# A change to a kernel

A Trainium2 kernel in raw Bass. Each change is traced through the code before it is run; then its result is given, and at the end why.

## The inputs

From the reference program:

~~~python
kernel_name = 'mk_seq_preln_d1_jaxref_r8_93c2b7'
_drawn_inputs = setup_inputs
def setup_inputs(seed: int=0):
    np.random.seed(seed)
    _w = jnp.asarray
    def _L0_attn_setup():
        import jax, jax.numpy as jnp
        import numpy as np
        B, T, D = (2, 256, 128)
        H, DH = (16, 64)
        BASE = 10000.0
        def _rotate_half(u):
            u1, u2 = (u[..., :u.shape[-1] // 2], u[..., u.shape[-1] // 2:])
            return jnp.concatenate((-u2, u1), axis=-1)
        def _rope_cos_sin(seq_len, dim, dtype):
            inv_freq = 1.0 / BASE ** (jnp.arange(0, dim, 2, dtype=jnp.float32) / dim)
            t = jnp.arange(seq_len, dtype=jnp.float32)
            freqs = jnp.einsum('i,j->ij', t, inv_freq)
            emb = jnp.concatenate((freqs, freqs), axis=-1)
            return (emb.astype(dtype), jnp.cos(emb).astype(dtype), jnp.sin(emb).astype(dtype))
        key = jax.random.key(seed)
        k1, k2, k3 = jax.random.split(key, 3)
        x = jax.random.normal(k1, (B, T, D), dtype=jnp.float32)
        qkv_w = jax.random.normal(k2, (3 * H * DH, D), dtype=jnp.float32) * np.sqrt(2.0 / (3 * H * DH))
        out_w = jax.random.normal(k3, (D, H * DH), dtype=jnp.float32) * np.sqrt(2.0 / D)
        return {'x': x, 'qkv_w': qkv_w, 'out_w': out_w}
    _L0_attn_in = _L0_attn_setup()
    def _L0_ffn_setup():
        import jax, jax.numpy as jnp
        import numpy as np
        CAPACITY_FACTOR = 1.25
        key = jax.random.key(seed)
        ks = jax.random.split(key, 6)
        B, S, H, E = (4, 512, 128, 8)
        scale = 1.0 / np.sqrt(H)
        return {'tokens': jax.random.normal(ks[0], (B, S, H), dtype=jnp.float32), 'gate_w': jax.random.normal(ks[1], (E, H), dtype=jnp.float32) * scale, 'w1': jax.random.normal(ks[2], (E, H, H), dtype=jnp.float32) * scale, 'b1': jax.random.normal(ks[3], (E, H), dtype=jnp.float32) * 0.01, 'w2': jax.random.normal(ks[4], (E, H, H), dtype=jnp.float32) * scale, 'b2': jax.random.normal(ks[5], (E, H), dtype=jnp.float32) * 0.01}
    _L0_ffn_in = _L0_ffn_setup()
    _d = {'L0_attn_x': _L0_attn_in['x'], 'L0_attn_qkv_w': _L0_attn_in['qkv_w'], 'L0_attn_out_w': _L0_attn_in['out_w'], 'L0_ffn_gate_w': _L0_ffn_in['gate_w'], 'L0_ffn_w1': _L0_ffn_in['w1'], 'L0_ffn_b1': _L0_ffn_in['b1'], 'L0_ffn_w2': _L0_ffn_in['w2'], 'L0_ffn_b2': _L0_ffn_in['b2']}
    _x0 = _d['L0_attn_x']
    _d['L0_attn_x'] = jax.random.normal(jax.random.fold_in(jax.random.key(seed), 1), (2, 1024, 128), dtype=_x0.dtype)
    del _x0
    return _d
def setup_inputs(seed=0):
    import zlib
    import numpy as np
    out = dict(_drawn_inputs(seed))
    spreads = {}
    factors = {}
    for name, (base, spread) in spreads.items():
        noise = np.random.default_rng([zlib.crc32(name.encode()), seed]).standard_normal(out[name].shape)
        drawn = base * np.exp(spread * noise) if base else spread * noise
        out[name] = jnp.asarray(drawn.astype(out[name].dtype))
    for name, factor in factors.items():
        out[name] = (out[name] * factor).astype(out[name].dtype)
    return out
~~~

## The kernel

This version passes the check below.

~~~python
from contextlib import ExitStack
import concourse.bass as bass
from concourse import mybir
F32 = mybir.dt.float32
F32R = mybir.dt.float32r
BF16 = mybir.dt.bfloat16
I32 = mybir.dt.int32
ALU = mybir.AluOpType
ACT = mybir.ActivationFunctionType
AX = mybir.AxisListType
P = 128
MASKED = -3.0e38
EPS = 1e-5
UNITS = [(0, 0), (0, 1), (1, 0), (1, 1)]
KT = [4, 8, 4, 8]
T_OF = [0, 4, 12, 16]
T_STEP = 24
LAG = 3
S_STEP = 16
SPREADS = 24
X_STEP = 4
J_STEP = 8
def step_order():
    events = [(u, ki) for u in range(4) for ki in range(KT[u])]
    extra = {
        (0, 0): [("J", 0)], (0, 1): [("J", 1)], (0, 2): [("J", 2)], (0, 3): [("Y", 1, 3), ("J", 3)],
        (1, 0): [("J", 4)], (1, 1): [("J", 5)], (1, 2): [("J", 6)], (1, 3): [("J", 7)],
        (1, 4): [("Y", 0, 0)], (1, 5): [("X", 0)], (1, 6): [("X", 1)],
        (2, 1): [("X", 2)], (2, 2): [("X", 3)], (2, 3): [("Y", 0, 1)],
        (3, 3): [("Y", 0, 2)],
    }
    order = []
    for n, (u, ki) in enumerate(events):
        order.append(("T", u, ki))
        order.append(("PV", 1 if n < LAG else 0, *events[n - LAG]))
        ahead = 1 if u == 3 else 0
        if UNITS[u][1] == 1:
            if ki < 4:
                order.append(("S", ahead, (u + 1) % 4, ki))
            if ki == 7:
                order.append(("S", ahead, (u + 2) % 4, 0))
        elif ki < 3:
            order.append(("S", 0, u + 1, ki + 1))
        order += extra.get((u, ki), [])
    return order
def exp_later(order):
    out = []
    held = [("S", 0, 1, 0)]
    for item in order:
        if item[0] == "S" and item[3] < 3:
            held.append(item)
            continue
        out.append(item)
        if item[0] == "T":
            out += held
            held = []
    return out
ORDER = step_order()
ACT_ORDER = exp_later(ORDER)
RING = 3
SHARED = [i for i in ORDER if i[0] in ("T", "J", "X", "Y")]
BANK = {item: n % RING for n, item in enumerate(SHARED)}
def bank_before(item, first, last):
    n, back = SHARED.index(item), 0
    while True:
        n -= 1
        if n < 0:
            if first:
                return None
            n, back = len(SHARED) - 1, 1
        was = SHARED[n]
        absent = (first and was[0] == "Y" and was[1] == 1) or (last and not back and was[0] in ("J", "X"))
        if BANK[was] == BANK[item] and not absent:
            return was, back
def attention_moe_kernel(nc, x, qkv_wT, out_wT, gate_wT, w1T, b1T, w2T, b2, cos, sin, ident_in, mask_in, lower_in, out):
    N, D = x.shape
    TILES = N // P
    B = 2
    QT = TILES // B
    E = gate_wT.shape[1]
    CAP = int(1.25 * N / E)
    PAIRS = qkv_wT.shape[1] // 384
    HEADS = 2 * PAIRS
    STEPS = 2 * PAIRS
    x_v = x.rearrange("(t p) d -> p t d", p=P)
    out_v = out.rearrange("(t p) d -> p t d", p=P)
    with ExitStack() as ctx:
        def sb(name, shape, dt=F32):
            return ctx.enter_context(nc.sbuf_tensor(name, shape, dt))
        def ps(name, shape, dt=F32):
            return ctx.enter_context(nc.psum_tensor(name, shape, dt))
        def sem(name):
            return ctx.enter_context(nc.semaphore(name))
        y = sb("y", [P, TILES, D])
        w_qkv = sb("w_qkv", [P, PAIRS * 384])
        w_out = sb("w_out", [P, HEADS, D])
        w_gate = sb("w_gate", [P, E])
        cos_s = sb("cos_s", [P, QT, 64])
        sin_s = sb("sin_s", [P, QT, 64])
        ident = sb("ident", [P, P])
        mask_f = sb("mask_f", [P, P])
        mask = sb("mask", [P, P], BF16)
        ident_b = sb("ident_b", [P, P], BF16)
        lower = sb("lower", [P, E, E])
        ones = sb("ones", [P, P])
        stats = sb("stats", [P, TILES, 6])
        mean_var = sb("mean_var", [P, TILES, 2])
        ve = sb("ve", [P, TILES])
        sd = sb("sd", [P, TILES])
        r0 = sb("r0", [P, TILES])
        r1 = sb("r1", [P, TILES])
        rstd = sb("rstd", [P, TILES])
        xnT = sb("xnT", [P, N])
        qkv = sb("qkv", [P, QT, 384])
        roped = sb("roped", [P, QT, 256])
        rope_sin = sb("rope_sin", [P, 4, 256])
        qk_pair = sb("qk_pair", [P, 2, 2, 512], F32R)
        q_st = sb("q_st", [P, 2, 2, 1024], F32R)
        k_hi = sb("k_hi", [P, 2, 2, 1024], F32R)
        k_lo = sb("k_lo", [P, 2, 2, 1024], F32R)
        v_st = sb("v_st", [P, 2, QT, 2, P], F32R)
        p0 = sb("p0", [P, 1280])
        p1 = sb("p1", [P, 3328])
        pt_hi0 = sb("pt_hi0", [P, 1408], F32R)
        pt_lo0 = sb("pt_lo0", [P, 1408], F32R)
        pt_hi1 = sb("pt_hi1", [P, 3456], F32R)
        pt_lo1 = sb("pt_lo1", [P, 3456], F32R)
        neg_max = sb("neg_max", [P, S_STEP])
        row_sum = sb("row_sum", [P, 4, 4])
        inv_sum = sb("inv_sum", [P, 4, 4])
        o_t = sb("o_t", [P, 2, 512])
        xn = roped[:, :, :].rearrange("p t (a d) -> p (t a) d", a=2)
        s_ps = ps("s_ps", [P, 2, 1024])
        o_ps = ps("o_ps", [P, 512])
        ring_ps = ps("ring_ps", [P, RING, 512])
        m_ps = ring_ps[:, 0, :]
        load_x = sem("load_x")
        load_c = sem("load_c")
        load_w = sem("load_w")
        load_o = sem("load_o")
        const_ready = sem("const_ready")
        ln_step = sem("ln_step")
        sd_ready = sem("sd_ready")
        xn_ready = sem("xn_ready")
        xn_turned = sem("xn_turned")
        xnT_ready = sem("xnT_ready")
        proj_done = sem("proj_done")
        qkv_ready = sem("qkv_ready")
        rope_part = sem("rope_part")
        rope_ready = sem("rope_ready")
        turned = sem("turned")
        qk_hi_ready = sem("qk_hi_ready")
        qk_ready = sem("qk_ready")
        spread = sem("spread")
        v_hi_ready = sem("v_hi_ready")
        v_ready = sem("v_ready")
        scores_ready = sem("scores_ready")
        max_ready = sem("max_ready")
        probs_ready = sem("probs_ready")
        pt_ready = sem("pt_ready")
        pt_hi_ready = sem("pt_hi_ready")
        pt_split = sem("pt_split")
        pv_done = sem("pv_done")
        o_ready = sem("o_ready")
        y_done = sem("y_done")
        inv_ready = sem("inv_ready")
        y_added = sem("y_added")
        gate_done = sem("gate_done")
        gate_step = sem("gate_step")
        gate_exp = sem("gate_exp")
        gate_shift = sem("gate_shift")
        count_part = sem("count_part")
        count_done = sem("count_done")
        flag_ready = sem("flag_ready")
        stored = sem("stored")
        fw_load = sem("fw_load")
        f_h = sem("f_h")
        f_z = sem("f_z")
        f_e = sem("f_e")
        f_act = sem("f_act")
        f_step = sem("f_step")
        f_y = sem("f_y")
        f_we = sem("f_we")
        f_add = sem("f_add")
        f_end = sem("f_end")
        lg = p0[:, 0:128].rearrange("p (t e) -> p t e", e=E)
        ex = p0[:, 128:256].rearrange("p (t e) -> p t e", e=E)
        pr = p0[:, 256:384].rearrange("p (t e) -> p t e", e=E)
        sel = p0[:, 384:512].rearrange("p (t e) -> p t e", e=E)
        wt = p0[:, 512:640].rearrange("p (t e) -> p t e", e=E)
        g_max = p0[:, 640:656]
        g_sum = p0[:, 656:672]
        g_inv = p0[:, 672:688]
        cnt = p0[:, 688:696]
        keep = p0[:, 696:704]
        any_kept = p0[:, 704:705]
        we = p0[:, 720:736]
        b1c = p0[:, 740:741]
        b2r = p0[0:1, 768:896]
        gt = p1[:, 0:1024].rearrange("p (t e j) -> p t e j", e=E, j=E)
        eq = p1[:, 1024:2048].rearrange("p (t e j) -> p t e j", e=E, j=E)
        z_s = p1[:, 2048:2560]
        e_s = p1[:, 2560:3072]
        w1_s = qkv[:, 0, 0:128]
        w2_s = qkv[:, 0, 128:256]
        hs = o_t[:, 0, :]
        flag = sb("flag", [P, 1], I32)
        def p_off(c, j):
            return sum((4 * c + i + 1) * P for i in range(j))
        def pt_cols(c, ki):
            start = 0
            for k in range(ki + 1):
                first = max(0, k - 4 * c)
                pad = 1 if first == 3 else 0
                width = (4 - first + pad) * P
                if k == ki:
                    return start, width, (first - pad) * P, pad * P
                start += width
        probs = [p0, p1]
        pt_hi = [pt_hi0, pt_hi1]
        pt_lo = [pt_lo0, pt_lo1]
        block = ctx.enter_context(nc.Block())
        def bank(item):
            return ring_ps[:, BANK[item], :]
        def s_cols(u, j):
            wide = UNITS[u][1] == 1
            return s_ps[:, j % 2, :] if wide else s_ps[:, j % 2, 512 * (j // 2):512 * (j // 2) + 512]
        def at(per_step, p, b, i):
            return p * (2 * per_step) + (b * per_step + i)
        def run(eng, step):
            for b in range(B):
                step(0, b, b == 0, False)
            with eng.Fori(1, PAIRS - 1) as p:
                for b in range(B):
                    step(p, b, False, False)
            for b in range(B):
                step(PAIRS - 1, b, False, b == 1)
        def skipped(item, first, last):
            back = item[0] in ("PV", "Y") and item[1] == 1
            ahead = item[0] in ("J", "X") or (item[0] == "S" and item[1] == 1)
            return (first and back) or (last and ahead)
        @block.sync
        def _(sp):
            sp.dma_start(y[:, 0:QT, :], x_v[:, 0:QT, :]).then_inc(load_x, 16)
            sp.dma_start(y[:, QT:TILES, :], x_v[:, QT:TILES, :]).then_inc(load_x, 16)
            sp.dma_start(ident[:, :], ident_in).then_inc(load_c, 16)
            sp.dma_start(w_qkv[:, :], qkv_wT).then_inc(load_w, 16)
            sp.dma_start(cos_s[:, :, :], cos).then_inc(load_c, 16)
            sp.dma_start(sin_s[:, :, :], sin).then_inc(load_c, 16)
            sp.dma_start(mask_f[:, :], mask_in).then_inc(load_c, 16)
            sp.dma_start(lower[:, :, :], lower_in).then_inc(load_c, 16)
            sp.dma_start(w_out[0:64, :, :], out_wT).then_inc(load_o, 16)
            sp.dma_start(w_out[64:128, :, :], out_wT).then_inc(load_o, 16)
            sp.dma_start(w_gate[:, :], gate_wT).then_inc(load_o, 16)
            def spread_step(p, b):
                for hf in range(2):
                    cols = slice(512 * hf, 512 * hf + 512)
                    for k in range(2):
                        sp.wait_ge(qk_ready, at(X_STEP, p, b, 2 * hf + k + 1))
                        for h in range(2):
                            for part in range(2):
                                src = qk_pair[64 * h:64 * h + 64, k, part, :].bitcast(F32)
                                if k:
                                    dst = (k_lo if part else k_hi)[:, b, h, cols].bitcast(F32)
                                    sp.dma_start(dst[0:64, :], src).then_inc(spread, 16)
                                    sp.dma_start(dst[64:128, :], src).then_inc(spread, 16)
                                else:
                                    dst = q_st[64 * part:64 * part + 64, b, h, cols].bitcast(F32)
                                    sp.dma_start(dst, src).then_inc(spread, 16)
            for b in range(B):
                spread_step(0, b)
            with sp.Fori(1, PAIRS) as p:
                for b in range(B):
                    spread_step(p, b)
            sp.wait_ge(y_added, 4 * STEPS)
            sp.dma_start(out_v, y[:, :, :]).then_inc(stored, 16)
            sp.wait_ge(stored, 16)
            sp.wait_ge(flag_ready, 1)
            kept = sp.value_load(flag[0:1, 0:1], min_val=0, max_val=1)
            with sp.If(kept):
                def load_expert(e):
                    sp.dma_start(w1_s, w1T[bass.ds(e, 1)].rearrange("a h f -> (a h) f")).then_inc(fw_load, 16)
                    sp.dma_start(w2_s, w2T[bass.ds(e, 1)].rearrange("a f g -> (a f) g")).then_inc(fw_load, 16)
                    sp.dma_start(b1c, b1T[bass.ds(e, 1)].rearrange("a f o -> (a f) o")).then_inc(fw_load, 16)
                    sp.dma_start(b2r, b2[bass.ds(e, 1)]).then_inc(fw_load, 16)
                load_expert(0)
                with sp.Fori(1, E) as e:
                    sp.wait_ge(f_add, e * 4)
                    load_expert(e)
                sp.wait_ge(f_add, 4 * E)
                sp.dma_start(out_v, y[:, :, :]).then_inc(stored, 16)
                sp.wait_ge(stored, 32)
            sp.nop()
        @block.gpsimd
        def _(pool):
            def rope(p, b, first):
                for hf in range(2):
                    t0 = 4 * hf
                    src = qkv[:, t0:t0 + 4, 0:256].rearrange("p t (s d) -> p t s d", d=64)
                    dst = roped[:, t0:t0 + 4, :].rearrange("p t (s d) -> p t s d", d=64)
                    by_sin = rope_sin[:, :, :].rearrange("p t (s d) -> p t s d", d=64)
                    def table(tab, lo, n):
                        return tab[:, t0:t0 + 4, lo:lo + n].unsqueeze(2).to_broadcast([P, 4, 4, n])
                    pool.wait_ge(qkv_ready, at(J_STEP, p, b, 4 * hf + 4))
                    if first:
                        pool.wait_ge(load_c, 16 * 5)
                        pool.wait_ge(xn_turned, 4)
                    else:
                        pool.wait_ge(turned, at(X_STEP, p, b - 1, 2 * hf + 2))
                    pool.tensor_tensor(dst, src, table(cos_s, 0, 64), ALU.mult).then_inc(rope_part, 1)
                    if hf or not first:
                        pool.wait_ge(rope_ready, at(2, p, b, hf))
                    pool.tensor_tensor(by_sin[:, :, :, 0:32], src[:, :, :, 32:64], table(sin_s, 0, 32),
                                       ALU.mult).then_inc(rope_part, 1)
                    pool.tensor_tensor(by_sin[:, :, :, 32:64], src[:, :, :, 0:32], table(sin_s, 32, 32),
                                       ALU.mult).then_inc(rope_part, 1)
                    pool.wait_ge(rope_part, at(6, p, b, 3 * hf + 3))
                    pool.tensor_tensor(dst, dst, by_sin, ALU.add).then_inc(rope_ready, 1)
            def values(p, b, reused):
                v = qkv[:, :, 256:384].rearrange("p t (h d) -> p t h d", d=64)
                if reused:
                    pool.wait_ge(pv_done, at(4, p, b - 2, 4))
                dst = v_st[:, b, :, :, :]
                pool.tensor_tensor(dst[:, :, :, 0:64], v, ones[:, 0:1].unsqueeze(2).unsqueeze(3).to_broadcast(
                    [P, QT, 2, 64]), ALU.mult).then_inc(v_hi_ready, 1)
                pool.wait_ge(v_hi_ready, at(1, p, b, 1))
                pool.tensor_tensor(dst[:, :, :, 64:128], v, dst[:, :, :, 0:64], ALU.subtract).then_inc(v_ready, 1)
            pool.wait_ge(const_ready, 7)
            for b in range(B):
                rope(0, b, b == 0)
                values(0, b, False)
            with pool.Fori(1, PAIRS) as p:
                for b in range(B):
                    rope(p, b, False)
                    values(p, b, True)
        @block.scalar
        def _(act):
            def deviation(n):
                act.wait_ge(ln_step, n)
                nc.scalar.activation(sd[:, :], ve[:, :], ACT.Sqrt).then_inc(sd_ready, 1)
            def xn_copy(n0):
                for g in range(4):
                    act.wait_ge(xn_turned, n0 + g + 1)
                    nc.scalar.activation(xnT[:, 512 * g:512 * g + 512], ring_ps[:, g % 2, :],
                                         ACT.Copy).then_inc(xnT_ready, 1)
            def project(p, b, t, first):
                if t == 0 and not first:
                    act.wait_ge(rope_ready, at(2, p, b, 0))
                    act.wait_ge(v_ready, at(1, p, b, 0))
                act.wait_ge(proj_done, at(J_STEP, p, b, t + 1))
                nc.scalar.activation(qkv[:, t, :], bank(("J", t))[:, 0:384], ACT.Copy).then_inc(qkv_ready, 1)
            def high(p, b, xi, first):
                hf, k = xi // 2, xi % 2
                if not (first and hf == 0):
                    act.wait_ge(spread, 16 * at(SPREADS, p, b, hf * SPREADS // 2))
                act.wait_ge(turned, at(X_STEP, p, b, xi + 1))
                nc.scalar.activation(qk_pair[:, k, 0, :], bank(("X", xi)), ACT.Copy,
                                     scale=1.0 if k else 0.125).then_inc(qk_hi_ready, 1)
            def exps(p, b, u, j, early):
                c = UNITS[u][1]
                w = (4 * c + j + 1) * P
                if j == 0 and not early:
                    act.wait_ge(pt_ready, at(T_STEP, p, b, [-8, 0, 4, 12][u]))
                act.wait_ge(max_ready, at(S_STEP, p, b, 4 * u + j + 1))
                o = p_off(c, j)
                nc.scalar.activation(probs[c][:, o:o + w], s_cols(u, j)[:, 0:w], ACT.Exp,
                                     bias=neg_max[:, 4 * u + j:4 * u + j + 1],
                                     accum_out=row_sum[:, u, j:j + 1]).then_inc(probs_ready, 1)
            def step(p, b, first, last):
                start = first or (isinstance(p, int) and p == 0)
                pend = []
                for item in ACT_ORDER:
                    if skipped(item, first, last):
                        continue
                    if item[0] == "T":
                        _, u, ki = item
                        c = UNITS[u][1]
                        if ki == 0 and not (first and u < 2):
                            act.wait_ge(pv_done, at(4, p, b, u - 1))
                        act.wait_ge(pt_ready, at(T_STEP, p, b, T_OF[u] + ki + 1))
                        o, w, _, pad = pt_cols(c, ki)
                        nc.scalar.activation(pt_hi[c][:, o + pad:o + w], bank(item)[:, 0:w - pad],
                                             ACT.Copy).then_inc(pt_hi_ready, 1)
                    elif item[0] == "PV":
                        _, d, u, ki = item
                        if ki == KT[u] - 1:
                            if not (first and d == 0 and u < 2):
                                act.wait_ge(y_done, at(4, p, b - d, u - 1))
                            act.wait_ge(pv_done, at(4, p, b - d, u + 1))
                            nc.scalar.activation(o_t[:, u % 2, :], o_ps[:, :], ACT.Copy).then_inc(o_ready, 1)
                    elif item[0] == "S":
                        _, d, u, j = item
                        exps(p, b + d, u, j, first and d == 0 and u < 2)
                    elif item[0] == "J":
                        project(p, b + 1, item[1], False)
                    elif item[0] == "X":
                        high(p, b + 1, item[1], False)
            deviation(1)
            xn_copy(0)
            for t in range(QT):
                project(0, 0, t, True)
            for xi in range(X_STEP):
                high(0, 0, xi, True)
            for j in range(4):
                exps(0, 0, 0, j, True)
            run(act, step)
            act.wait_ge(y_done, 4 * STEPS - 2)
            act.wait_ge(pv_done, 4 * STEPS)
            nc.scalar.activation(o_t[:, 1, :], o_ps[:, :], ACT.Copy).then_inc(o_ready, 1)
            deviation(2)
            xn_copy(4)
            act.wait_ge(gate_shift, 1)
            nc.scalar.activation(ex, lg, ACT.Exp).then_inc(gate_exp, 1)
            act.wait_ge(flag_ready, 1)
            kept = act.value_load(flag[0:1, 0:1], min_val=0, max_val=1)
            with act.If(kept):
                with act.Fori(0, E) as e:
                    act.wait_ge(fw_load, e * 64 + 64)
                    for g in range(4):
                        act.wait_ge(f_h, e * 4 + (g + 1))
                        nc.scalar.activation(z_s, o_ps[:, :], ACT.Identity, bias=b1c).then_inc(f_z, 1)
                        act.wait_ge(f_z, e * 4 + (g + 1))
                        nc.scalar.activation(e_s, z_s, ACT.Exp, scale=-1.0).then_inc(f_e, 1)
            act.nop()
        @block.vector
        def _(dve):
            def layernorm(k):
                for t in range(TILES):
                    nc.vector.bn_stats(stats[:, t, :], y[:, t, :]).then_inc(gate_step, 1)
                dve.wait_ge(gate_step, link[0] + TILES)
                for t in range(TILES):
                    nc.vector.bn_aggr(mean_var[:, t, :], stats[:, t, :]).then_inc(gate_step, 1)
                dve.wait_ge(gate_step, link[0] + 2 * TILES)
                link[0] += 2 * TILES
                nc.vector.tensor_scalar(ve[:, :], mean_var[:, :, 1], EPS, None, ALU.add).then_inc(ln_step, 1)
                dve.wait_ge(sd_ready, k)
                after(nc.vector.reciprocal(r0[:, :], sd[:, :]))
                after(nc.vector.tensor_tensor(r1[:, :], r0[:, :], r0[:, :], ALU.mult))
                after(nc.vector.tensor_tensor(r1[:, :], r1[:, :], ve[:, :], ALU.mult))
                after(nc.vector.tensor_scalar(r1[:, :], r1[:, :], -0.5, 1.5, ALU.mult, ALU.add))
                after(nc.vector.tensor_tensor(rstd[:, :], r0[:, :], r1[:, :], ALU.mult))
                for t in range(TILES):
                    ins = nc.vector.tensor_scalar(xn[:, t, :], y[:, t, :], mean_var[:, t, 0:1], rstd[:, t:t + 1],
                                                  ALU.subtract, ALU.mult)
                    ins.then_inc(xn_ready, 1)
            link = [0]
            def after(ins):
                ins.then_inc(gate_step, 1)
                link[0] += 1
                dve.wait_ge(gate_step, link[0])
            def low(p, b, xi):
                k = xi % 2
                dve.wait_ge(qk_hi_ready, at(X_STEP, p, b, xi + 1))
                nc.vector.scalar_tensor_tensor(out=qk_pair[:, k, 1, :], in0=bank(("X", xi)),
                                               scalar=1.0 if k else 0.125, in1=qk_pair[:, k, 0, :],
                                               op0=ALU.mult, op1=ALU.subtract).then_inc(qk_ready, 1)
            def maxes(p, b, u, j):
                w = (4 * UNITS[u][1] + j + 1) * P
                dve.wait_ge(scores_ready, at(S_STEP, p, b, 4 * u + j + 1))
                nc.vector.tensor_reduce(neg_max[:, 4 * u + j:4 * u + j + 1], s_cols(u, j)[:, 0:w], AX.X, ALU.max,
                                        negate=True).then_inc(max_ready, 1)
            def add_y(p, b, u, item):
                c = UNITS[u][1]
                dve.wait_ge(probs_ready, at(S_STEP, p, b, 4 * u + 4))
                nc.vector.reciprocal(inv_sum[:, u, :], row_sum[:, u, :]).then_inc(inv_ready, 1)
                dve.wait_ge(inv_ready, at(4, p, b, u + 1))
                dve.wait_ge(y_done, at(4, p, b, u + 1))
                for j in range(4):
                    rows = y[:, QT * (b % 2) + 4 * c + j, :]
                    ins = nc.vector.scalar_tensor_tensor(out=rows, in0=bank(item)[:, j * P:(j + 1) * P],
                                                         scalar=inv_sum[:, u, j:j + 1], in1=rows,
                                                         op0=ALU.mult, op1=ALU.add)
                ins.then_inc(y_added, 1)
            def step(p, b, first, last):
                for item in ORDER:
                    if skipped(item, first, last):
                        continue
                    if item[0] == "T":
                        _, u, ki = item
                        c = UNITS[u][1]
                        o, w, _, pad = pt_cols(c, ki)
                        dve.wait_ge(pt_hi_ready, at(T_STEP, p, b, T_OF[u] + ki + 1))
                        nc.vector.tensor_tensor(pt_lo[c][:, o + pad:o + w], bank(item)[:, 0:w - pad],
                                                pt_hi[c][:, o + pad:o + w], ALU.subtract).then_inc(pt_split, 1)
                    elif item[0] == "S":
                        maxes(p, b + item[1], item[2], item[3])
                    elif item[0] == "Y":
                        if not (first and item[1] == 0 and item[2] == 0):
                            dve.wait_ge(y_added, at(4, p, b - item[1], item[2]))
                        add_y(p, b - item[1], item[2], item)
                    elif item[0] == "X":
                        low(p, b + 1, item[1])
            nc.vector.memset(ones[:, :], 1.0).then_inc(const_ready, 1)
            for t in (pt_hi0, pt_lo0, pt_hi1, pt_lo1):
                n = t.shape[1]
                nc.vector.memset(t[:, n - 256:n - 128].bitcast(F32), 0.0).then_inc(const_ready, 1)
            dve.wait_ge(load_c, 16 * 5)
            nc.vector.tensor_copy(mask[:, :], mask_f[:, :]).then_inc(const_ready, 1)
            nc.vector.tensor_copy(ident_b[:, :], ident[:, :]).then_inc(const_ready, 1)
            dve.wait_ge(load_x, 32)
            layernorm(1)
            for xi in range(X_STEP):
                low(0, 0, xi)
            for j in range(4):
                maxes(0, 0, 0, j)
            maxes(0, 0, 1, 0)
            run(dve, step)
            dve.wait_ge(y_added, 4 * STEPS - 1)
            add_y(PAIRS - 1, 1, 3, ("Y", 1, 3))
            dve.wait_ge(y_added, 4 * STEPS)
            layernorm(2)
            dve.wait_ge(gate_done, 1)
            logits = m_ps[:, 0:TILES * E].rearrange("p (t e) -> p t e", e=E)
            wide = [P, TILES, E]
            after(nc.vector.tensor_reduce(g_max, logits, AX.X, ALU.max))
            nc.vector.tensor_tensor(lg, logits, g_max.unsqueeze(2).to_broadcast(wide), ALU.subtract).then_inc(gate_shift, 1)
            dve.wait_ge(gate_exp, 1)
            after(nc.vector.tensor_reduce(g_sum, ex, AX.X, ALU.add))
            after(nc.vector.reciprocal(g_inv, g_sum))
            after(nc.vector.tensor_tensor(pr, ex, g_inv.unsqueeze(2).to_broadcast(wide), ALU.mult))
            other = pr.unsqueeze(2).to_broadcast([P, TILES, E, E])
            own = pr.unsqueeze(3).to_broadcast([P, TILES, E, E])
            nc.vector.tensor_tensor(gt, other, own, ALU.is_gt).then_inc(gate_step, 1)
            link[0] += 1
            after(nc.vector.tensor_tensor(eq, other, own, ALU.is_equal))
            after(nc.vector.tensor_tensor(eq, eq, lower[:, :, :].unsqueeze(1).to_broadcast([P, TILES, E, E]), ALU.mult))
            after(nc.vector.tensor_tensor(gt, gt, eq, ALU.add))
            after(nc.vector.tensor_reduce(sel, gt, AX.X, ALU.add))
            after(nc.vector.tensor_scalar(sel, sel, 2.0, None, ALU.is_lt))
            nc.vector.tensor_reduce(cnt, sel.rearrange("p t e -> p e t"), AX.X, ALU.add).then_inc(count_part, 1)
            dve.wait_ge(count_done, 1)
            after(nc.vector.tensor_scalar(keep, m_ps[:, 256:256 + E], float(CAP), None, ALU.is_le))
            after(nc.vector.tensor_reduce(any_kept, keep, AX.X, ALU.max))
            nc.vector.tensor_copy(flag[:, :], any_kept).then_inc(flag_ready, 1)
            dve.wait_ge(flag_ready, 1)
            kept = dve.value_load(flag[0:1, 0:1], min_val=0, max_val=1)
            with dve.If(kept):
                after(nc.vector.tensor_tensor(sel, sel, keep.unsqueeze(1).to_broadcast(wide), ALU.mult))
                after(nc.vector.tensor_tensor(wt, pr, sel, ALU.mult))
                with dve.Fori(0, E) as e:
                    nc.vector.tensor_copy(we.unsqueeze(2), wt[:, :, bass.ds(e, 1)]).then_inc(f_we, 1)
                    for g in range(4):
                        dve.wait_ge(f_e, e * 4 + (g + 1))
                        nc.vector.tensor_scalar(e_s, e_s, 1.0, None, ALU.add).then_inc(f_step, 1)
                        dve.wait_ge(f_step, e * 8 + (2 * g + 1))
                        nc.vector.reciprocal(e_s, e_s).then_inc(f_step, 1)
                        dve.wait_ge(f_step, e * 8 + (2 * g + 2))
                        nc.vector.tensor_tensor(hs, z_s, e_s, ALU.mult).then_inc(f_act, 1)
                        dve.wait_ge(f_we, e + 1)
                        dve.wait_ge(f_y, e * 4 + (g + 1))
                        for j in range(4):
                            rows = y[:, 4 * g + j, :]
                            ins = nc.vector.scalar_tensor_tensor(out=rows, in0=m_ps[:, j * P:(j + 1) * P],
                                                                 scalar=we[:, 4 * g + j:4 * g + j + 1], in1=rows,
                                                                 op0=ALU.mult, op1=ALU.add)
                        ins.then_inc(f_add, 1)
                        dve.wait_ge(f_add, e * 4 + (g + 1))
            dve.nop()
        @block.tensor
        def _(pe):
            def turn_xn(n0):
                for g in range(4):
                    pe.wait_ge(xn_ready, n0 + 4 * g + 4)
                    if g >= 2:
                        pe.wait_ge(xnT_ready, n0 // 4 + g - 1)
                    for t in range(4):
                        mm = nc.tensor.transpose(ring_ps[:, g % 2, t * P:(t + 1) * P], xn[:, 4 * g + t, :], ident[:, :])
                    mm.then_inc(xn_turned, 1)
            def taken(p, b, item):
                if item[0] == "T":
                    pe.wait_ge(pt_split, at(T_STEP, p, b, T_OF[item[1]] + item[2] + 1))
                elif item[0] == "J":
                    pe.wait_ge(qkv_ready, at(J_STEP, p, b, item[1] + 1))
                elif item[0] == "X":
                    pe.wait_ge(qk_ready, at(X_STEP, p, b, item[1] + 1))
                else:
                    pe.wait_ge(y_added, at(4, p, b, item[2] + 1))
            def bank_free(p, b, item, first, last):
                before = bank_before(item, first, last)
                if before is None:
                    pe.wait_ge(qk_ready, X_STEP)
                    return
                was, back = before
                own = {"T": 0, "J": 1, "X": 1, "Y": -was[1] if was[0] == "Y" else 0}[was[0]]
                taken(p, b - back + own, was)
            def project(p, b, t):
                w = w_qkv[:, bass.ds(p * 384, 384)] if b < 2 else w_qkv[:, bass.ds(p * 384 + 384, 384)]
                col = (QT * (b % 2) + t) * P
                nc.tensor.matmul(bank(("J", t))[:, 0:384], xnT[:, col:col + P], w, start=True, stop=True).then_inc(proj_done, 1)
            def turn(p, b, xi):
                hf, k = xi // 2, xi % 2
                pe.wait_ge(rope_ready, at(2, p, b, hf + 1))
                for t in range(4):
                    src = roped[:, 4 * hf + t, k * P:(k + 1) * P]
                    mm = nc.tensor.transpose(bank(("X", xi))[:, t * P:(t + 1) * P], src, ident[:, :])
                mm.then_inc(turned, 1)
            def scores(p, b, u, j, early):
                h, c = UNITS[u]
                qt = 4 * c + j
                width = (qt + 2) // 2 * 2 * P
                if not early:
                    back = 4 if c == 0 and j >= 2 else 2
                    pe.wait_ge(probs_ready, at(S_STEP, p, b, 4 * u + j + 1 - back))
                if j == 0:
                    pe.wait_ge(spread, 16 * at(SPREADS, p, b, SPREADS // 2 * (c + 1)))
                q = q_st[:, b % 2, h, qt * P:(qt + 1) * P]
                for lo in range(0, width, 512):
                    hi = min(lo + 512, width)
                    diag = lo <= qt * P < hi
                    o = s_cols(u, j)[:, lo:hi]
                    nc.tensor.matmul(o, q, k_hi[:, b % 2, h, lo:hi], start=True, stop=False)
                    mm = nc.tensor.matmul(o, q, k_lo[:, b % 2, h, lo:hi], start=False, stop=not diag)
                mm = nc.tensor.matmul(s_cols(u, j)[:, qt * P:(qt + 1) * P], ident_b[:, :], mask[:, :],
                                      start=False, stop=True)
                mm.then_inc(scores_ready, 1)
            def values(p, b, u, ki):
                h, c = UNITS[u]
                pe.wait_ge(pt_split, at(T_STEP, p, b, T_OF[u] + ki + 1))
                o, w, first_col, _ = pt_cols(c, ki)
                v = v_st[:, b % 2, ki, h, :]
                last = ki == KT[u] - 1
                nc.tensor.matmul(o_ps[:, first_col:512], v, pt_hi[c][:, o:o + w], start=(ki == 0), stop=False)
                mm = nc.tensor.matmul(o_ps[:, first_col:512], v, pt_lo[c][:, o:o + w], start=False, stop=last)
                if last:
                    mm.then_inc(pv_done, 1)
            def output(p, b, u, item):
                h = UNITS[u][0]
                pe.wait_ge(o_ready, at(4, p, b, u + 1))
                head = p * 2 + h if b >= 0 else p * 2 + (h - 2)
                w = w_out[:, bass.ds(head, 1), :].rearrange("p a d -> p (a d)")
                for j in range(4):
                    mm = nc.tensor.matmul(bank(item)[:, j * P:(j + 1) * P], o_t[:, u % 2, j * P:(j + 1) * P], w,
                                          start=True, stop=True)
                mm.then_inc(y_done, 1)
            def step(p, b, first, last):
                for item in ORDER:
                    if skipped(item, first, last):
                        continue
                    if item[0] in ("T", "J", "X", "Y"):
                        bank_free(p, b, item, first, last)
                    if item[0] == "T":
                        _, u, ki = item
                        c = UNITS[u][1]
                        if ki == 0:
                            pe.wait_ge(probs_ready, at(S_STEP, p, b, 4 * u + 4))
                        j0 = max(0, ki - 4 * c)
                        for j in range(j0, 4):
                            o = p_off(c, j) + ki * P
                            mm = nc.tensor.transpose(bank(item)[:, (j - j0) * P:(j - j0 + 1) * P],
                                                     probs[c][:, o:o + P], ident[:, :])
                        mm.then_inc(pt_ready, 1)
                    elif item[0] == "PV":
                        _, d, u, ki = item
                        if ki == 0:
                            if not (first and u == 0):
                                pe.wait_ge(o_ready, at(4, p, b, u))
                            if u == 0:
                                pe.wait_ge(v_ready, at(1, p, b, 1))
                        values(p, b - d, u, ki)
                    elif item[0] == "S":
                        scores(p, b + item[1], item[2], item[3], False)
                    elif item[0] == "J":
                        project(p, b + 1, item[1])
                    elif item[0] == "X":
                        turn(p, b + 1, item[1])
                    elif item[0] == "Y":
                        output(p, b - item[1], item[2], item)
            pe.wait_ge(load_c, 16 * 5)
            turn_xn(0)
            pe.wait_ge(xnT_ready, 4)
            pe.wait_ge(load_w, 16)
            pe.wait_ge(load_o, 48)
            pe.wait_ge(const_ready, 7)
            for t in range(QT):
                for was in range(t):
                    if BANK["J", was] == BANK["J", t]:
                        taken(0, 0, ("J", was))
                project(0, 0, t)
            taken(0, 0, ("J", QT - 1))
            for xi in range(X_STEP):
                for was in range(xi):
                    if BANK["X", was] == BANK["X", xi]:
                        taken(0, 0, ("X", was))
                turn(0, 0, xi)
            for j in range(4):
                scores(0, 0, 0, j, True)
            scores(0, 0, 1, 0, False)
            run(pe, step)
            for ki in range(8 - LAG, 8):
                values(PAIRS - 1, 1, 3, ki)
            pe.wait_ge(y_added, 4 * STEPS - 1)
            pe.wait_ge(pt_split, T_STEP * STEPS)
            output(PAIRS - 1, 1, 3, ("Y", 1, 3))
            pe.wait_ge(y_added, 4 * STEPS)
            turn_xn(TILES)
            pe.wait_ge(xnT_ready, 8)
            for t in range(TILES):
                mm = nc.tensor.matmul(m_ps[:, t * E:(t + 1) * E], xnT[:, t * P:(t + 1) * P], w_gate[:, :],
                                      start=True, stop=True)
            mm.then_inc(gate_done, 1)
            pe.wait_ge(count_part, 1)
            nc.tensor.matmul(m_ps[:, 256:256 + E], ones[:, :], cnt, start=True, stop=True).then_inc(count_done, 1)
            pe.wait_ge(flag_ready, 1)
            kept = pe.value_load(flag[0:1, 0:1], min_val=0, max_val=1)
            with pe.If(kept):
                with pe.Fori(0, E) as e:
                    pe.wait_ge(fw_load, e * 64 + 64)
                    for g in range(4):
                        nc.tensor.matmul(o_ps[:, :], w1_s, xnT[:, 512 * g:512 * g + 512],
                                         start=True, stop=True).then_inc(f_h, 1)
                        pe.wait_ge(f_act, e * 4 + (g + 1))
                        for j in range(4):
                            o = m_ps[:, j * P:(j + 1) * P]
                            nc.tensor.matmul(o, hs[:, j * P:(j + 1) * P], w2_s, start=True, stop=False)
                            mm = nc.tensor.matmul(o, ones[0:1, :], b2r, start=False, stop=True)
                        mm.then_inc(f_y, 1)
                        pe.wait_ge(f_add, e * 4 + (g + 1))
            pe.nop()
def kernel(L0_attn_x, L0_attn_qkv_w, L0_attn_out_w, L0_ffn_gate_w, L0_ffn_w1, L0_ffn_b1, L0_ffn_w2, L0_ffn_b2):
    import numpy as np
    import concourse.bacc as bacc
    from concourse.bass_utils import run_bass_kernel_spmd
    f32 = np.float32
    nb, T, D = L0_attn_x.shape
    N = nb * T
    E = L0_ffn_gate_w.shape[0]
    HD = L0_attn_out_w.shape[1]
    DH = 64
    pairs = HD // 128
    c = np.ascontiguousarray
    inv_freq = (f32(1.0) / np.power(f32(10000.0), np.arange(0, DH, 2, dtype=f32) / f32(DH))).astype(f32)
    freqs = np.arange(T, dtype=f32)[:, None] * inv_freq[None, :]
    cosv, sinv = np.cos(freqs).astype(f32), np.sin(freqs).astype(f32)
    cos = np.concatenate([cosv, cosv], 1).reshape(T // 128, 128, DH).transpose(1, 0, 2)
    sin = np.concatenate([-sinv, sinv], 1).reshape(T // 128, 128, DH).transpose(1, 0, 2)
    arrays = {
        "x": c(np.asarray(L0_attn_x).reshape(N, D)),
        "qkv_wT": c(np.asarray(L0_attn_qkv_w).reshape(3, pairs, 128, D).transpose(3, 1, 0, 2).reshape(D, 3 * HD)),
        "out_wT": c(np.asarray(L0_attn_out_w).reshape(D, HD // DH, DH).transpose(2, 1, 0)),
        "gate_wT": c(np.asarray(L0_ffn_gate_w).T),
        "w1T": c(np.asarray(L0_ffn_w1).transpose(0, 2, 1)),
        "b1T": c(np.asarray(L0_ffn_b1).reshape(E, D, 1)),
        "w2T": c(np.asarray(L0_ffn_w2).transpose(0, 2, 1)),
        "b2": c(np.asarray(L0_ffn_b2)),
        "cos": c(cos),
        "sin": c(sin),
        "ident_in": np.eye(128, dtype=f32),
        "mask_in": np.triu(np.full((128, 128), MASKED, dtype=f32), 1),
        "lower_in": c(np.broadcast_to(np.tril(np.ones((E, E), dtype=f32), -1), (128, E, E))),
    }
    nc = bacc.Bacc("TRN2", target_bir_lowering=False, num_devices=1)
    args = [nc.dram_tensor(f"in_{k}", a.shape, mybir.dt.from_np(a.dtype), kind="ExternalInput").ap()
            for k, a in arrays.items()]
    out = nc.dram_tensor("out_y", (N, D), F32, kind="ExternalOutput").ap()
    attention_moe_kernel(nc, *args, out)
    r = run_bass_kernel_spmd(nc, [{f"in_{k}": a for k, a in arrays.items()}], core_ids=[0])
    return r.results[0]["out_y"].reshape(nb, T, D)
~~~

## The check

Each version is built for the chip and then run in the instruction-level simulator with its race detector on. The run must end, and the outputs must be finite and agree with the reference within bounds. A version can fail by a data race, a semaphore race, a deadlock, NaN or inf, wrong values, a read of memory that it has not written, or a refusal by the build. The simulator fills memory that was never written with NaN and refuses most reads of bytes that still belong to an earlier tile. The race detector takes semaphore waits and drains, with what follows from them, as order. Queue order serves between TensorE's matmuls and transposes, except in the row-tile case below; on another engine it does not order a compute instruction's write after an earlier compute instruction's read, whatever the distance. It also counts as data races, when nothing orders them, two engines on one PSUM bank and 32-partition quadrant, reads included; two matmuls from different row tiles of one tiling mode into one bank and quadrant; and two Pool instructions in which different Q7 cores both read or both write the same 16 partitions, the cores being counted from each operand's start partition. A wait on an engine's compute instruction covers its earlier compute instructions. Most reads of SBUF or PSUM bytes last written under another tensor's name are refused, padding included.

## Change 1, to the kernel above

~~~diff
--- before.py
+++ after.py
@@ -17,7 +17,7 @@
 T_STEP = 24
 LAG = 3
 S_STEP = 16
-SPREADS = 24
+SPREADS = 16
 X_STEP = 4
 J_STEP = 8
 def step_order():
@@ -114,10 +114,9 @@
         qkv = sb("qkv", [P, QT, 384])
         roped = sb("roped", [P, QT, 256])
         rope_sin = sb("rope_sin", [P, 4, 256])
-        qk_pair = sb("qk_pair", [P, 2, 2, 512], F32R)
+        qk_pair = sb("qk_pair", [P, 2, 2, 2, 512], F32R)
         q_st = sb("q_st", [P, 2, 2, 1024], F32R)
-        k_hi = sb("k_hi", [P, 2, 2, 1024], F32R)
-        k_lo = sb("k_lo", [P, 2, 2, 1024], F32R)
+        k_st = sb("k_st", [P, 2, 2, 2, 1024], F32R)
         v_st = sb("v_st", [P, 2, QT, 2, P], F32R)
         p0 = sb("p0", [P, 1280])
         p1 = sb("p1", [P, 3328])
@@ -258,15 +257,14 @@
                     for k in range(2):
                         sp.wait_ge(qk_ready, at(X_STEP, p, b, 2 * hf + k + 1))
                         for h in range(2):
-                            for part in range(2):
-                                src = qk_pair[64 * h:64 * h + 64, k, part, :].bitcast(F32)
+                            rows = slice(64 * h, 64 * h + 64)
+                            for half in (slice(0, 64), slice(64, 128)):
                                 if k:
-                                    dst = (k_lo if part else k_hi)[:, b, h, cols].bitcast(F32)
-                                    sp.dma_start(dst[0:64, :], src).then_inc(spread, 16)
-                                    sp.dma_start(dst[64:128, :], src).then_inc(spread, 16)
+                                    sp.dma_start(k_st[half, b, h, :, cols].bitcast(F32),
+                                                 qk_pair[rows, hf, 1, :, :].bitcast(F32)).then_inc(spread, 16)
                                 else:
-                                    dst = q_st[64 * part:64 * part + 64, b, h, cols].bitcast(F32)
-                                    sp.dma_start(dst, src).then_inc(spread, 16)
+                                    sp.dma_start(q_st[half, b, h, cols].bitcast(F32),
+                                                 qk_pair[rows, hf, 0, half.start // 64, :].bitcast(F32)).then_inc(spread, 16)
             for b in range(B):
                 spread_step(0, b)
             with sp.Fori(1, PAIRS) as p:
@@ -351,10 +349,10 @@
                 nc.scalar.activation(qkv[:, t, :], bank(("J", t))[:, 0:384], ACT.Copy).then_inc(qkv_ready, 1)
             def high(p, b, xi, first):
                 hf, k = xi // 2, xi % 2
-                if not (first and hf == 0):
-                    act.wait_ge(spread, 16 * at(SPREADS, p, b, hf * SPREADS // 2))
+                if not first:
+                    act.wait_ge(spread, 16 * at(SPREADS, p, b - 1, (hf + 1) * SPREADS // 2))
                 act.wait_ge(turned, at(X_STEP, p, b, xi + 1))
-                nc.scalar.activation(qk_pair[:, k, 0, :], bank(("X", xi)), ACT.Copy,
+                nc.scalar.activation(qk_pair[:, hf, k, 0, :], bank(("X", xi)), ACT.Copy,
                                      scale=1.0 if k else 0.125).then_inc(qk_hi_ready, 1)
             def exps(p, b, u, j, early):
                 c = UNITS[u][1]
@@ -449,10 +447,10 @@
                 link[0] += 1
                 dve.wait_ge(gate_step, link[0])
             def low(p, b, xi):
-                k = xi % 2
+                hf, k = xi // 2, xi % 2
                 dve.wait_ge(qk_hi_ready, at(X_STEP, p, b, xi + 1))
-                nc.vector.scalar_tensor_tensor(out=qk_pair[:, k, 1, :], in0=bank(("X", xi)),
-                                               scalar=1.0 if k else 0.125, in1=qk_pair[:, k, 0, :],
+                nc.vector.scalar_tensor_tensor(out=qk_pair[:, hf, k, 1, :], in0=bank(("X", xi)),
+                                               scalar=1.0 if k else 0.125, in1=qk_pair[:, hf, k, 0, :],
                                                op0=ALU.mult, op1=ALU.subtract).then_inc(qk_ready, 1)
             def maxes(p, b, u, j):
                 w = (4 * UNITS[u][1] + j + 1) * P
@@ -608,8 +606,8 @@
                     hi = min(lo + 512, width)
                     diag = lo <= qt * P < hi
                     o = s_cols(u, j)[:, lo:hi]
-                    nc.tensor.matmul(o, q, k_hi[:, b % 2, h, lo:hi], start=True, stop=False)
-                    mm = nc.tensor.matmul(o, q, k_lo[:, b % 2, h, lo:hi], start=False, stop=not diag)
+                    nc.tensor.matmul(o, q, k_st[:, b % 2, h, 0, lo:hi], start=True, stop=False)
+                    mm = nc.tensor.matmul(o, q, k_st[:, b % 2, h, 1, lo:hi], start=False, stop=not diag)
                 mm = nc.tensor.matmul(s_cols(u, j)[:, qt * P:(qt + 1) * P], ident_b[:, :], mask[:, :],
                                       start=False, stop=True)
                 mm.then_inc(scores_ready, 1)
~~~

### Trace

1. Hunks in order.
 - `SPREADS` goes from 24 to 16: the count of DMAs per step used with semaphore `spread`.
 - `qk_pair` gains a leading dimension of 2 for `hf`. `k_hi` and `k_lo` merge into `k_st` [P, 2, 2, 2, 1024], indexed b, h, part.
 - `spread_step`: each k DMA now moves both parts, and the q DMA takes its part from `half.start // 64`. All increment `spread` by 16.
 - `high`: the wait on `spread` moves to step b-1, and the output is slot `hf`.
 - `low`: output and `in1` move to slot `hf`.
 - `scores`: reads `k_st[..., 0, ...]` and `k_st[..., 1, ...]`.

2. Does the SBUF still fit? Growth is 8192 bytes a partition, with 32768 for `k_st` replacing 2 x 16384. Total in declaration order:
 - y 8192, w_qkv 12288, w_out 8192, w_gate 32: 28704.
 - cos and sin 4096, ident 512, mask_f 512, mask 256, ident_b 256, lower 256, ones 512: 35104.
 - stats 384, mean_var 128, five small ones 320: 35936.
 - xnT 8192, qkv 12288, roped 8192, rope_sin 4096: 68704.
 - qk_pair 16384, q_st 16384, k_st 32768, v_st 16384: 150624.
 - p0 5120, p1 13312, pt of group 0 11264, pt of group 1 27648: 207968.
 - neg_max, row_sum and inv_sum 192, o_t 4096, flag 4: 212260.
 The Trainium skill's SBUF page gives 224 KiB less 16 KiB of descriptor scratch, about 208 KiB. The margin is about 600 bytes, or a little less with `flag` padded to 32. It fits on the printed tensors. Small constants of the builder are not printed, so a little doubt stays.

3. Do the DMA counts agree with 16? Per `hf`, k=0 gives 2 heads x 2 halves = 4 and k=1 gives 4. That is 8 per `hf`, 16 per step, so `SPREADS // 2` = 8 matches one `hf`.

4. Shapes and contents. `k_st[half, b, h, :, cols]` is [64, 2, 512], with a step of 1024 between parts. `qk_pair[rows, hf, 1, :, :]` is [64, 2, 512]. Dim 0 alone walks partitions. Part 0 holds high values and part 1 low ones in both partition halves, as `k_hi` and `k_lo` did. For q, rows 0:64 receive part 0 and rows 64:128 part 1, the same as before. The values are right if the order is right.

5. Is the matmul operand legal? `k_st[:, b % 2, h, 0, lo:hi]` is [128, up to 512] F32R, contiguous, all 128 partitions, written by the two half DMAs under the same name. Nothing in it differs in kind from the old `k_hi` slice.

6. Is `qk_pair` slot reuse protected? For step b, `high` at hf=0 waits `at(16, p, b-1, 8)`, meaning hf=0 of the step before. At hf=1 it waits `at(16, p, b-1, 16)`. For p=0, b=1 these are 16*8 = 128 and 16*16 = 256. For p=1, b=0 they are 16*(32-16+8) = 384 and 512. The intended counts are right. `low` overwrites part 1 only after `qk_hi_ready`, so it inherits the wait. Whether 128 truly means "the eight hf=0 DMAs" is the next question.

7. Can a wait on `spread` be met by other increments? In the old code, `high` for hf=1 waited for all 12 DMAs of hf=0 of its own step, the first step included, because the exemption was only `first and hf == 0`. So `qk_ready` could not reach 3 before `spread` reached 192, and SP could not issue an hf=1 DMA earlier. Every threshold was then the sum of everything issued so far.

8. The new prologue by hand. `high(0, 0, xi, True)` takes no wait on `spread` for xi = 0..3. PE does turns 0, 1, 2 and 3 under `rope_ready` and the bank waits, which concern only `qk_ready`. DVE does `low` 0..3 and `qk_ready` climbs to 4. SP waits `qk_ready` >= 1 and issues 4 q DMAs, at >= 2 it issues 4 k DMAs, at >= 3 it issues 4 more and at >= 4 the last 4. SP has no wait on `spread` between them. Sixteen DMAs can be in flight, with 256 increments to come.

9. PE then reaches `scores(0, 0, 0, 0, True)`. With c=0 and j=0 it does `pe.wait_ge(spread, 16 * at(SPREADS, 0, 0, 8))`, a wait for 128. Increments from the eight hf=1 DMAs can fill that count while an hf=0 DMA is unfinished. Could the SP queue order them? The skill's DMA page says completion is not FIFO per issuing engine, and that two DMAs in flight on one semaphore can let a threshold pass before the earlier data has landed. These transfers have 64 partitions outermost and so spread over 16 engines, each posting its own +1. Nothing orders the last hf=0 increment before the first hf=1 increment.

10. Does another wait of PE close it? `rope_ready`, `taken` on `qk_ready` and `bank_free` show the source was computed, not that the DMA landed. The next full wait is `scores(0, 0, 1, 0, False)`, needing 256, and it comes after unit 0 has read `q_st` and `k_st`. The race stands. A matching data race follows on those reads.

11. A middle step. For step b+1, X2 and X3 are turned at (2, 1) and (2, 2). The scores of unit 0 come at u=3, ki=0 with the threshold for 8 DMAs of b+1. The new `high` at hf=1 waits only for step b, so both groups of b+1 may again be in flight. The same ambiguous wait recurs in each later step. The c=1 wait is for the total of 16 of its own step. PE passes it at ("S", 1, 1, 0), before the next X items, so nothing newer is issued by then and that one is exact. The ACT wait for 8 of step b-1 is already exceeded for the same reason.

12. Are `q_st` and `k_st` overwritten too early? Step b+1 writes slot (b+1) % 2, last read by scores of b-1. PE issued those before turning X of b+1, and `turned` leads to `qk_ready` and to SP. That reuse is ordered.

13. Deadlock? `high` waits only for older DMAs, whose issue depends on older `qk_ready` values, so no cycle appears.

14. Weighing. Values, shapes, counts and space hold. The fault is the removed own-step wait: the 128 threshold in the prologue can be met by either group's increments. It is present structurally on every schedule and is met at the first score. The expected report is a semaphore race on `spread`, with a data race on `k_st` or `q_st` as the other possible name for the same hole.

Verdict before the run: it fails with a semaphore race (chance of passing: 12 in 100).

### Result

The version failed with a semaphore race.

~~~text
SemaphoreRace: PE (I-2740) waits for semaphore $117 spread >= 128, which can be met by SP (I-64) (incremented it to 16), SP (I-65) (incremented it to 32), SP (I-66) (incremented it to 48), SP (I-67) (incremented it to 64), SP (I-69) (incremented it to 80), SP (I-70) (incremented it to 96), SP (I-71) (incremented it to 112), SP (I-72) (incremented it to 128) and also by SP (I-65) (incremented it to 32), SP (I-66) (incremented it to 48), SP (I-67) (incremented it to 64), SP (I-69) (incremented it to 80), SP (I-70) (incremented it to 96), SP (I-71) (incremented it to 112), SP (I-72) (incremented it to 128), SP (I-74) (incremented it to 144): on hardware the wait may pass after either.
~~~

## Trying a fix

Step 9 found it: I-2740 is the wait for 128 in `scores(0, 0, 0, 0, True)`, SP's I-64 to I-72 are the eight hf=0 DMAs, and I-74, likely the first hf=1 DMA, can stand in for I-64. Each half needs its own count.

~~~diff
--- before.py
+++ after.py
@@ -18,5 +18,5 @@
 LAG = 3
 S_STEP = 16
-SPREADS = 16
+SPREADS = 8
 X_STEP = 4
 J_STEP = 8
@@ -151,5 +151,5 @@
         qk_hi_ready = sem("qk_hi_ready")
         qk_ready = sem("qk_ready")
-        spread = sem("spread")
+        spread = [sem("spread0"), sem("spread1")]
         v_hi_ready = sem("v_hi_ready")
         v_ready = sem("v_ready")
@@ -262,8 +262,8 @@
                                 if k:
                                     sp.dma_start(k_st[half, b, h, :, cols].bitcast(F32),
-                                                 qk_pair[rows, hf, 1, :, :].bitcast(F32)).then_inc(spread, 16)
+                                                 qk_pair[rows, hf, 1, :, :].bitcast(F32)).then_inc(spread[hf], 16)
                                 else:
                                     sp.dma_start(q_st[half, b, h, cols].bitcast(F32),
-                                                 qk_pair[rows, hf, 0, half.start // 64, :].bitcast(F32)).then_inc(spread, 16)
+                                                 qk_pair[rows, hf, 0, half.start // 64, :].bitcast(F32)).then_inc(spread[hf], 16)
             for b in range(B):
                 spread_step(0, b)
@@ -351,5 +351,5 @@
                 hf, k = xi // 2, xi % 2
                 if not first:
-                    act.wait_ge(spread, 16 * at(SPREADS, p, b - 1, (hf + 1) * SPREADS // 2))
+                    act.wait_ge(spread[hf], 16 * at(SPREADS, p, b - 1, SPREADS))
                 act.wait_ge(turned, at(X_STEP, p, b, xi + 1))
                 nc.scalar.activation(qk_pair[:, hf, k, 0, :], bank(("X", xi)), ACT.Copy,
@@ -601,5 +601,5 @@
                     pe.wait_ge(probs_ready, at(S_STEP, p, b, 4 * u + j + 1 - back))
                 if j == 0:
-                    pe.wait_ge(spread, 16 * at(SPREADS, p, b, SPREADS // 2 * (c + 1)))
+                    pe.wait_ge(spread[c], 16 * at(SPREADS, p, b, SPREADS))
                 q = q_st[:, b % 2, h, qt * P:(qt + 1) * P]
                 for lo in range(0, width, 512):
~~~

Each semaphore gains 8 x 16 = 128 a step, and the next step's DMAs on it follow ACT's wait for all earlier ones, so every threshold is exact. Scores with c=1 also read hf=0 columns, but PE has already waited for `spread[0]` of that step at unit 0. SBUF use is unchanged, and one more semaphore is needed. The remaining risk is a second fault hidden in the reuse of `qk_pair` or `k_st`, which the order of waits appears to exclude. Chance of passing: 92 in 100.

The patched version passed the check.

The run confirms that one semaphore per half closes the reported race and that no fault it hid shows in the check; the patched version was not run on a chip. It cures the fault at the cost of one more semaphore, and gives up neither the doubled `qk_pair` nor the merged `k_st`. "Each half needs its own count" is too strong: an own-step wait in `high`, as before, would also serve, at the price of not having the DMAs of both halves in flight together.

## Why change 1 failed

The deciding rule, on the DMA page of the Trainium skill, is that DMAs in flight on one semaphore can fill each other's count. Before the change, `act.wait_ge(spread, 16 * at(SPREADS, p, b, hf * SPREADS // 2))` held each `high` of the second half, in the prologue too, until its own first half had landed. A chip would be harmed: matmuls could read stale or unwritten `q_st` or `k_st` (not run).

The trace in hindsight. The forecast of change 1 was right. Steps 8 and 9 decided it, with the right threshold and the right two groups. Step 7 is false in "Every threshold was then the sum of everything issued so far": at PE's wait for 12*16 = 192 all 24 DMAs (384) could be issued. It was safe because ACT's own wait for 192 came before any hf=1 issue, so those increments came after the counted ones. The byte sum, 212260 against about 208 KiB, recounts correctly, and since the run reached the race report, step 2's doubt about space is settled. Step 11's recurrence in later steps is sound by the code, but the report names only the first wait. The data race of step 10 was not reported; the patched version closes the same hole.

To carry over. When double-buffering lets a second group of DMAs start before the first has landed, check every partial threshold on their shared semaphore: a count short of everything that may be in flight needs a semaphore per buffer or an earlier exact wait before the next group is issued.
